# A change to a kernel

A Trainium2 kernel in raw Bass. Each change is traced through the code before it is run; then its result is given, and at the end why.

## The inputs

From the reference program:

~~~python
kernel_name = 'mk_gnn_preln_d2_gnn_r8_34df1c'
~~~

The reference program's inputs, by name, type and shape:

~~~text
x: float32 [12500, 128]
src: int32 [200000]
dst: int32 [200000]
edge_attr_128: float32 [200000, 128]
edge_weight1: float32 [200000, 1]
L0_gnn_eps: float32 [1]
L0_gnn_W1: float32 [128, 128]
L0_gnn_b1: float32 [128]
L0_gnn_W2: float32 [128, 128]
L0_gnn_b2: float32 [128]
L1_gnn_gamma: float32 [128]
L1_gnn_beta: float32 [128]
L1_gnn_Wt: float32 [256, 128]
L1_gnn_bt: float32 [128]
L1_gnn_Wq: float32 [128, 128]
L1_gnn_bq: float32 [128]
L1_gnn_Wk: float32 [128, 128]
L1_gnn_bk: float32 [128]
L1_gnn_Wv: float32 [128, 128]
L1_gnn_bv: float32 [128]
~~~

## The kernel

This version passes the check below. Parts that the changes do not touch are left out, as marked.

~~~python
from contextlib import ExitStack
import numpy as np
import concourse.bass as bass
from concourse import mybir
from concourse.alu_op_type import AluOpType as ALU
F32 = mybir.dt.float32
I32 = mybir.dt.int32
BF16 = mybir.dt.bfloat16
ACT = mybir.ActivationFunctionType
AX = mybir.AxisListType
P = 128
D = 128
N = 12500
E = 200000
WIN = 40
SUB = 2
BLOCK = P * SUB
BPC = 8
CHUNK = BPC * BLOCK
COLS = BPC * SUB
NCH = -(-E // CHUNK)
NBLK = NCH * BPC
QUADS = COLS // 4
CW = BPC * WIN
SPAN = 264
BIG = 1e30
FAR = 1e38
TILES = -(-(N + WIN) // P)
NP = TILES * P
PARTS = 4
WIDE = 96
QSPAN = SPAN - WIN + WIDE
NW = -(-(N + QSPAN) // P) * P
GT = 7
GROUPS = TILES // GT
GN = GT * P
HALF = GN // 2
PB = 112
KB = NBLK // PB
LN_EPS = 1e-5
SM_EPS = 1e-16
PEEL = 4
# ... lines 43 to 45 left out
MT = 2
MW = MT * P
# ... lines 48 to 50 left out
def wait(eng, sem, value):
    if isinstance(value, int) and value <= 0:
        return
    eng.wait_ge(sem, value)
def wait_alone(eng, ready, sem, value):
    if isinstance(value, int):
        wait(eng, sem, value)
        return
    value = eng.to_reg(value)
    eng.wait_ge(ready, 1)
    eng.wait_ge(sem, value)
def engine_loop(eng, start, end):
    return eng.bass.Fori(start, end, engines=[eng.engine], hint_back_edge=True, head_slot={eng.engine: 0})
# ... lines 64 to 69 left out
        self.last = base is None and n == NCH - 1
        self.at = n if base is None else None
# ... lines 72 to 83 left out
def over_stages(eng, step, deep=4, peel=PEEL, ahead=0):
    def at(base, n):
        step(*(Chunk(base, n - k) if base is not None or 0 <= n - k < NCH else None for k in range(-ahead, deep)))
    for n in range(peel):
        at(None, n)
    with engine_loop(eng, 0, (NCH - peel - 2) // 4) as i:
        for n in range(peel, peel + 4):
            at(i, n)
    for n in range(NCH - 2, NCH + deep - 1):
        at(None, n)
def bcast_mid(ap, shape):
    return ap.unsqueeze(2).to_broadcast(shape)
def build_gnn(nc, a):
    with ExitStack() as ctx:
        def sb(name, shape, dt=F32):
            return ctx.enter_context(nc.sbuf_tensor(name, shape, dt))
        h0 = nc.dram_tensor("h0_rows", [NP, D], F32, kind="Internal").ap()
        res = nc.dram_tensor("residual_rows", [NP, D], F32, kind="Internal").ap()
        arow = nc.dram_tensor("source_rows", [NP, D], F32, kind="Internal").ap()
        qk = nc.dram_tensor("qk_cols", [D, NW], F32, kind="Internal").ap()
        ck = nc.dram_tensor("qk_bias_cols", [1, NW], F32, kind="Internal").ap()
        fades = nc.dram_tensor("fades", [2, SPAN], F32, kind="Internal").ap()
        first = nc.dram_tensor("first_starts", [1, NBLK + NCH], F32, kind="Internal").ap()
        g = {
            "acc": sb("acc", [P, NW]),
            "ident": sb("ident", [P, P]),
            "ones": sb("ones", [P, P]),
            "iota": sb("iota", [P, WIN]),
# ... lines 112 to 116 left out
            "span": sb("span", [1, 1], I32),
            "spots": [sb("spots_first", [1, NCH]), sb("spots_later", [1, NCH])],
            "spot": sb("spot", [1, NCH]),
            "pos": sb("pos", [1, NCH], I32),
            "idx0": sb("idx0", [P, COLS], I32),
            "rows_init": sb("rows_init", [33, 1]),
            "ln_eps": sb("ln_eps", [P, 1]),
            "eps1": sb("eps1", [P, 1]),
            "spare": sb("spare", [1, 1]),
        }
        for k in ("weights_in", "spot_ready", "raw0_in", "start_out", "start_in", "cleared", "rows_ready", "edge_in"):
            g[k] = ctx.enter_context(nc.semaphore(k))
# ... lines 129 to 136 stand in the diff
    def sb(self, name, shape, dt=F32):
        return self.ctx.enter_context(self.nc.sbuf_tensor(f"{self.name}_{name}", shape, dt))
    def two(self, name, shape, dt=F32):
        return [self.sb(f"{name}{j}", shape, dt) for j in range(2)]
    def ps(self, name, shape=(P, 512)):
        return self.ctx.enter_context(self.nc.psum_tensor(f"{self.name}_{name}", list(shape), F32))
    def sem(self, name):
        s = self.ctx.enter_context(self.nc.semaphore(f"{self.name}_{name}"))
        self.sems.append(s)
        return s
    def sem2(self, name):
        return [self.sem(f"{name}_{j}") for j in range(2)]
    def renew(self):
        self.nc.gpsimd.dma_reset()
        self.done()
    def done(self):
        numbers = sorted(s.num for s in self.sems)
        at = 0
        while at < len(numbers):
            end = at
            while end + 1 < len(numbers) and numbers[end + 1] == numbers[end] + 1:
                end += 1
            self.nc.sync.sem_clear(range(numbers[at], numbers[end] + 1))
            at = end + 1
        self.nc.all_engine_barrier()
def head(nc, a, g, first, qk, ck, hs0, weights):
    with ExitStack() as ctx:
        st = Stage(nc, ctx, "head")
        iota_i = st.sb("iota_i", [P, WIN], I32)
        tiles_i = st.sb("tiles_i", [1, NCH], I32)
        zero = st.sb("zero", [P, NW - NP])
        zero_ready, pads_out, init_ready = st.sem("zero_ready"), st.sem("pads_out"), st.sem("init_ready")
        zeroed, identity_ready, iota_ready = st.sem("zeroed"), st.sem("identity_ready"), st.sem("iota_ready")
        eps_in, ones_ready, float_ready = st.sem("eps_in"), st.sem("ones_ready"), st.sem("float_ready")
        idx_in, acc_ready = st.sem("idx_in"), st.sem("acc_ready")
# ... lines 172 to 176 left out
        steps_i, steps = st.sb("steps_i", [1, NCH], I32), st.sb("steps", [1, NCH])
# ... lines 178 to 190 left out
        block = ctx.enter_context(nc.Block())
        @block.sync
        def _(sp):
            sp.dma_start(by_block[:, :, :], a["dst_blocks"].rearrange("(k p) e -> p k e", p=PB)).then_inc(blocks_in, 16)
            sp.dma_start(g["idx0"][:, :], a["src_chunks"][0:1].rearrange("a p k -> p (a k)")).then_inc(idx_in, 16)
            sp.dma_start(by_edge[:, :, :], a["dst_cols"].rearrange("p (b s) -> p b s", s=SUB)).then_inc(dst_in, 16)
            sp.dma_start(g["eps1"][:, :], a["eps"].to_broadcast([P, 1])).then_inc(eps_in, 16)
            for tile, rows in weights:
                sp.dma_start(tile[:, :], rows).then_inc(g["weights_in"], 16)
            sp.wait_ge(zero_ready, 1)
            sp.dma_start(qk[:, NP:NW], zero[:, :]).then_inc(pads_out, 16)
            sp.dma_start(ck[:, NP:NW], zero[0:1, :]).then_inc(pads_out, 16)
            sp.wait_ge(start_ready, 2)
            sp.dma_start(first, start[:, :]).then_inc(g["start_out"], 16)
            sp.wait_ge(pads_out, 32)
        @block.gpsimd
        def _(gp):
            gp.memset(g["ident"][:, :], 0.0).then_inc(zeroed, 1)
            gp.iota(iota_i[:, :], pattern=[[1, WIN]], base=0, channel_multiplier=0).then_inc(iota_ready, 1)
            gp.iota(tiles_i[:, :], pattern=[[P, NCH]], base=0, channel_multiplier=0).then_inc(iota_ready, 1)
            gp.iota(steps_i[:, :], pattern=[[MW, NCH]], base=0, channel_multiplier=0).then_inc(steps_ready, 1)
            gp.wait_ge(zeroed, 1)
            gp.affine_select(out=g["ident"][:, :], in_=g["ident"][:, :], compare_op=ALU.not_equal, fill=1.0,
                             base=0, pattern=[[-1, P]], channel_multiplier=1).then_inc(identity_ready, 1)
            gp.wait_ge(identity_ready, 1)
            gp.wait_ge(idx_in, 16)
            gather_chunk(gp, g["idx0"], a["x"], hs0, g["raw0_in"])
        @block.scalar
        def _(act):
            act.wait_ge(ones_ready, 1)
            act.activation(g["acc"][:, :], g["ones"][:, 0:1].to_broadcast([P, NW]), ACT.Copy, scale=0.0).then_inc(acc_ready, 1)
            act.wait_ge(acc_ready, 1)
        @block.vector
        def _(v):
# ... lines 225 to 287 left out
            v.tensor_tensor(g["span"][0:1, 0:1], widest[:, :], again[:, :], ALU.add).then_inc(judged, 1)
# ... lines 289 to 293 left out
        def _(pe):
            pe.wait_ge(identity_ready, 1)
            def turn(column, out, ready, turned):
                pe.wait_ge(ready, 1)
                for k in range(KB):
                    at = 512 * (k // 4) + PB * (k % 4)
                    mm = pe.matmul(out[0:1, at:at + PB], column[:, k:k + 1], g["ident"][0:PB, 0:PB], start=True, stop=True)
                mm.then_inc(turned, 1)
            turn(low, low_ps, low_ready, low_turned)
            turn(high, high_ps, high_ready, high_turned)
# ... lines 304 to 320 left out
    v.tensor_copy(g["spot"][:, :], g["spots"][1][:, :]).then_inc(w["tables"], 1)
# ... lines 322 to 329 left out
def spot(eng, reg, g, c):
    eng.load([reg], g["pos"][0:1, bass.ds(c, 1)])
    return eng.snap(reg, min_val=0, max_val=NP - MW)
# ... lines 333 to 343 left out
    return eng.snap(reg, min_val=0, max_val=N)
def inside(eng, reg):
    return eng.snap(reg, min_val=0, max_val=SPAN - WIN)
def moment_buffers(st, g, name, tiles=MT):
# ... lines 348 to 351 left out
def moments(v, x, m, s, c, tables, tiles=MT):
# ... lines 353 to 370 left out
def gather_chunk(gp, idx, rows, out, done, op=ALU.bypass, cols=range(COLS)):
# ... lines 372 to 374 left out
def gin_sweeps(nc, a, g, h0, first, res, arow, qk, ck):
    with ExitStack() as ctx:
        st = Stage(nc, ctx, "gin")
        W = {k: st.sb("w_" + k, [P, D]) for k in ("W1", "W2", "Wt", "Wq", "WkT", "b2", "bt")}
# ... lines 379 to 385 left out
        span = nc.values_load(g["span"][0:1, 0:1], min_val=0, max_val=N + WIN)
# ... lines 387 to 404 left out
        bank = [qk_bank, c_bank]
# ... lines 406 to 410 left out
        hot_ready, sums_ready, added = st.sem("hot_ready"), st.sem("sums_ready"), st.sem("added")
        s1, s2 = moment_sems(st, "s1"), moment_sems(st, "s2")
        xg_in, h_out = st.sem2("xg_in"), st.sem2("h_out")
        sg, sr, s0 = moment_sems(st, "sg"), moment_sems(st, "sr"), moment_sems(st, "s0")
# ... lines 415 to 419 left out
        weights_in, spot_ready = g["weights_in"], g["spot_ready"]
# ... lines 421 to 423 left out
        nc.vector.tensor_copy(g["spot"][:, :], g["spots"][0][:, :]).then_inc(spot_ready, 1)
# ... lines 425 to 427 left out
        for eng in (nc.tensor, nc.scalar, nc.vector):
# ... lines 429 to 431 left out
        one = lambda rows, G: rows[G:G + 1].rearrange("a p t d -> p (a t) d")
# ... lines 433 to 435 left out
        rows_at = lambda rows, at: rows[bass.ds(at, MW), :].rearrange("(t p) d -> p t d", p=P)
        with nc.Fori(0, span + 1, WIN):
            with nc.Block() as block:
# ... lines 439 to 483 left out
                def _(gp):
                    def step(f, bk, p1, p2, r4, a5):
                        if f and f.at != 0:
                            if f.at == 3:
                                gp.wait_ge(w["tables"], 7)
                            if f.at == RAW:
                                for u in range(2):
                                    gp.wait_ge(h_out[u], 16 * (GROUPS // 2))
                            wait(gp, idx_in[f.k], landed(f) // (16 * COLS) * 16 if f.at is not None else 16 * (f.g + (1 if f.k else 0)))
                            wait(gp, sums_ready, f.c - 3)
                            hold(gp, g, held, f.c - 1)
                            gather_chunk(gp, idx[f.k], a["x"] if f.at is not None and f.at < RAW else h0, hs[f.k], gathered[f.k])
                    over_stages(gp, step, 6, MID_PEEL)
                    gp.wait_ge(sums_ready, NCH - 1)
                    gather_chunk(gp, g["idx0"], a["x"], hs0, raw0_again)
                    gp.wait_ge(raw0_again, 16 * COLS)
# ... lines 500 to 554 left out
                    def step(f, bk, p1, p2, r4, a5):
                        if p2:
                            turn(p2)
                        if p1:
                            turn_own(p1)
                            first_product(p1)
                            second_product(p1)
                        if p2:
                            by_source(p2)
                            by_target(p2)
                        if bk:
                            add_rows(bk)
                    over_stages(pe, step, 6, MID_PEEL)
                @block.scalar
                def _(act):
# ... lines 570 to 574 left out
                    def node_rows(G):
# ... lines 576 to 578 left out
                        for t in range(GT):
                            act.activation(hg[u][:, t, :], xg[u][:, t, :], ACT.Relu, bias=m["shift"][:, t:t + 1],
                                           scale=m["rstd"][:, t:t + 1]).then_inc(hg_ready, 1)
                        act.wait_ge(hg_ready, (G + 1) * GT)
                        act.dma_start(one(h_groups, G), hg[u][:, :, :]).then_inc(h_out[u], 16)
                    def edge_rows(n):
                        deviation(act, mr, sr, n, g, COLS)
                        act.wait_ge(sr["shift"], n + 1)
                        for k in range(COLS):
                            act.activation(hs[n][:, k, :], hs[n][:, k, :], ACT.Relu, bias=mr["shift"][:, k:k + 1],
                                           scale=mr["rstd"][:, k:k + 1]).then_inc(rows_normed, 1)
                    def norm0(m):
                        wait(act, s0["shift"], m.c + 1)
                        wait(act, s["z_ps"], m.c)
                        for t in range(MT):
                            act.activation(h0n[:, t, :], x[m.j][:, t, :], ACT.Relu, bias=m0["shift"][:, t:t + 1],
                                           scale=m0["rstd"][:, t:t + 1]).then_inc(s["h0n"], 1)
# ... lines 596 to 603 left out
                    def affine(m):
                        wait(act, s["t_ps"], m.c + 1)
                        wait(act, s["q_ps"], m.c)
                        act.activation(hT[:, :], t_ps, ACT.Identity, bias=col["beta"][:, 0:1],
                                       scale=col["gamma"][:, 0:1]).then_inc(s["hT"], 1)
# ... lines 609 to 617 left out
                    def norm1(m):
                        wait(act, s1["shift"], m.c + 1)
                        wait(act, s["r"], m.c)
                        for t in range(MT):
                            act.activation(h2[:, t, :], x1[:, t, :], ACT.Relu, bias=m1["shift"][:, t:t + 1],
                                           scale=m1["rstd"][:, t:t + 1]).then_inc(s["h2"], 1)
                    def norm2(m):
                        wait(act, s2["shift"], m.c + 1)
                        wait(act, s["t_ps"], m.c)
                        for t in range(MT):
                            act.activation(hn[:, t, :], h2[:, t, :], ACT.Identity, bias=m2["shift"][:, t:t + 1],
                                           scale=m2["rstd"][:, t:t + 1]).then_inc(s["hn"], 1)
                    def step(f, bk, p1, p2, r4, a5):
                        if p1:
                            take_own(p1)
                            relu(p1)
                        if p2:
                            affine(p2)
                        if p1:
                            deviation(act, m1, s1, p1.c, g)
                        if p2:
                            query(p2)
                        if bk:
                            deviation(act, m0, s0, bk.c, g)
                        if p1:
                            norm1(p1)
                        if bk:
                            norm0(bk)
                        if p2:
                            key(p2)
                        if p1:
                            deviation(act, m2, s2, p1.c, g)
                            norm2(p1)
                        if bk and bk.at is not None and bk.at < RAW:
                            edge_rows(bk.at)
                        if f and f.at is not None and f.at < len(groups):
                            for G in groups[f.at]:
                                node_root(G)
                                if G > 0:
                                    node_rows(G - 1)
                            if G == GROUPS - 1:
                                node_rows(G)
                    over_stages(act, step, 6, MID_PEEL)
                @block.vector
                def _(v):
# ... lines 663 to 698 left out
                    def add_sums(bk):
                        load_bases(v, dve_regs, g, bk.c)
                        for b in range(BPC):
# ... lines 702 to 706 left out
                            wait(v, added, bk.c * BPC + b)
                            v.tensor_tensor(g["acc"][:, bass.ds(at, WIN)], g["acc"][:, bass.ds(at, WIN)],
                                            sums[bk.j][:, b * WIN:(b + 1) * WIN], ALU.add).then_inc(added, 1)
                    def step(f, bk, p1, p2, r4, a5):
# ... lines 711 to 717 left out
                        if p1:
                            wait(v, s["h2"], p1.c * MT)
# ... lines 720 to 724 left out
                        if bk:
                            wait(v, s["h0n"], bk.c * MT)
                            scales(v, m0, s0, bk.c)
                        if p1:
                            wait(v, s["hn"], p1.c * MT)
# ... lines 730 to 732 left out
                        if f and f.at is not None and f.at < len(groups):
# ... lines 734 to 737 left out
                            if G == GROUPS - 1:
                                node_scales(G)
                        if bk:
                            add_sums(bk)
                    over_stages(v, step, 6, MID_PEEL)
# ... lines 743 to 749 stand in the diff
        wgt = st.two("wgt", [P, COLS])
# ... lines 751 to 789 stand in the diff
        nc.sync.dma_start(g["start"][:, :], first).then_inc(start_in, 16)
# ... lines 791 to 803 stand in the diff
            with nc.Block() as block:
                @block.sync
                def _(sp):
                    def loads(f):
                        c, h, j = f.c, f.h, f.j
                        if f.at == 0:
                            sp.wait_ge(w["tables"], 7)
                        load_span(sp, sp_reg, g, c)
                        k, uses = f.two_before
                        if f.at != 0:
                            for q in range(QUADS):
                                wait(sp, gathered[k][q], 64 * uses)
                            sp.dma_start(idx[j][:, :], src[bass.ds(c, 1)].rearrange("a p k -> p (a k)")).then_inc(idx_in[j], 16)
                        for half in range(2):
                            wait(sp, s["pre_ps"], QUADS * (c - 1) + 2 * half + 2)
                            sp.dma_start(evT[half][:, :],
                                         a["edge_attr_cols"][bass.ds(c, 1), :, half * CHUNK // 2:(half + 1) * CHUNK // 2].rearrange(
                                             "a d e -> d (a e)")).then_inc(ev_in[half], 16)
                        wait(sp, s["attn"], c - 1)
                        sp.dma_start(wgt[j][:, :], a["wgt_cols"][:, bass.ds(c * COLS, COLS)]).then_inc(wgt_in[j], 16)
                        wait(sp, s["sc_q"], QUADS * (c - 1))
                        at = window(sp, sp_reg)
                        sp.dma_start(qw[j][:, :], qk[:, bass.ds(at, QSPAN)]).then_inc(qw_in[j], 16)
                        wait(sp, s["biased"], BPC * (c - 1))
                        at = window(sp, sp_reg)
                        sp.dma_start(cw[j][:, :], ck[:, bass.ds(at, SPAN)].to_broadcast([P, SPAN])).then_inc(qw_in[j], 16)
                    def spread_fade(bk):
# ... lines 831 to 842 stand in the diff
                        if f:
                            if f.at == 3:
                                gp.wait_ge(w["tables"], 7)
                            wait(gp, idx_in[f.j], 16 * (f.h + f.j))
                            wait(gp, s["t_used"], PARTS * (f.c - 3))
                            hold(gp, g, held, f.c)
                            for q in range(QUADS):
                                gather_chunk(gp, g["idx0"] if f.at == 0 else idx[f.j], arow, t[f.k], gathered[f.k][q],
                                             cols=range(4 * q, 4 * q + 4))
                    over_chunks(gp, step)
                @block.tensor
                def _(pe):
                    spread_starts(pe, g, w, capped, bank)
                    def turn_rows(f, q):
# ... lines 857 to 864 left out
                        pe.matmul(pre_ps[:, :], w_edge[:, :], evT[q // 2][:, 512 * (q % 2):512 * (q % 2 + 1)],
                                  start=False, stop=True, skip_group_check=True).then_inc(s["pre_ps"], 1)
                    def turn_gelu(f, q):
# ... lines 868 to 870 left out
                        for k in range(4):
                            mm = pe.transpose(t_ps[:, k * P:(k + 1) * P], tT[q % 2][:, k * P:(k + 1) * P], g["ident"][:, :])
                        mm.then_inc(s["t_ps"], 1)
                    def scores(f, q):
                        c, h, j = f.c, f.h, f.j
                        if q == 0:
                            wait(pe, qw_in[j], 32 * (h + 1))
                            wait(pe, s["biased"], BPC * c)
                        for n in range(4 * q, 4 * q + 4):
                            if n % SUB == 0:
                                off = inside(pe, pe_regs[f.k][n // SUB])
                            o = 512 * (n // half) + (n % half) * WIN
                            mm = pe.matmul(sc_ps[:, o:o + WIDE], tT[q % 2][:, (n % 4) * P:(n % 4 + 1) * P],
                                           qw[j][:, bass.ds(off, WIDE)], start=True, stop=True)
                        mm.then_inc(s["sc_q"], 1)
                    def turn_scores(bk):
                        c = bk.c
                        wait(pe, s["xm"], c + 1)
                        wait(pe, s["bm"], c)
                        for k in range(BPC // 2):
                            mm = pe.transpose(xm_bank[0:2 * WIN, k * P:(k + 1) * P], xm[:, k * 2 * WIN:(k + 1) * 2 * WIN],
                                              g["ident"][:, :])
                        mm.then_inc(s["xm_ps"], 1)
                    def spread_maxima(bk):
                        c = bk.c
                        wait(pe, s["bm"], c + 1)
                        wait(pe, s["below"], BPC * c)
                        for k in range(BPC // 2):
                            mm = pe.matmul(row_bank[0:1, k * 2 * WIN:(k + 1) * 2 * WIN], bm[:, k:k + 1],
                                           g["ident"][0:2 * WIN, 0:2 * WIN], start=True, stop=True)
                        mm.then_inc(s["bm_ps"], 1)
                    def spread_running(bk):
                        wait(pe, s["raised"], BPC * (bk.c + 1))
                        pe.matmul(row_bank[:, 0:SPAN], g["ones"][0:1, :], mnew[:, :], start=True, stop=True).then_inc(s["mnew_ps"], 1)
                    def sums(bk):
                        c, h, j = bk.c, bk.h, bk.j
                        wait(pe, s["t_sb"], QUADS * (c + 1))
                        wait(pe, s["e_hot"], c + 1)
                        wait(pe, s["added"], c)
                        wait(pe, s["sadded"], c)
                        pe.matmul(sum_ps[:, 0:QSPAN], zeros[0:1, 0:P], zeros[:, :], start=True, stop=True, skip_group_check=True)
                        pe.matmul(tot_ps[0:33, 0:SPAN], zeros[0:1, 0:33], zeros[:, 0:SPAN], start=True, stop=True, skip_group_check=True)
                        for b in range(BPC):
                            off = inside(pe, pe_regs[bk.k][b])
                            for k in range(b * SUB, (b + 1) * SUB):
                                mm = pe.matmul(sum_ps[:, bass.ds(off, WIDE)], t[bk.k][:, k, :], e_hot[j][:, k, :],
                                               start=False, stop=True, skip_group_check=True)
                            if (b + 1) % (BPC // PARTS) == 0:
                                mm.then_inc(s["t_used"], 1)
                        for b in range(BPC):
                            off = inside(pe, pe_regs[bk.k][b])
                            for k in range(b * SUB, (b + 1) * SUB):
# ... lines 923 to 934 stand in the diff
                            scores(f, 0)
                        if mid:
                            spread_maxima(mid)
                        if f:
                            turn_rows(f, 2)
                            turn_gelu(f, 1)
                            scores(f, 1)
                            turn_rows(f, 3)
                            turn_gelu(f, 2)
                            scores(f, 2)
                            turn_gelu(f, 3)
                            scores(f, 3)
                        if mid:
# ... lines 948 to 954 stand in the diff
                        wait(act, s["pre_ps"], QUADS * f.c + q + 1)
                        wait(act, s["t_ps"], QUADS * f.c + q - 1)
                        wait(act, s["sc_q"], QUADS * f.c + q - 1)
                        act.activation(tT[q % 2][:, :], pre_ps[:, :], ACT.Gelu).then_inc(s["tT_sb"], 1)
                    def copy_t(f, q):
                        wait(act, s["t_ps"], QUADS * f.c + q + 1)
                        act.activation(t[f.k][:, 4 * q:4 * q + 4, :].rearrange("p k d -> p (k d)"), t_ps[:, :],
                                       ACT.Copy).then_inc(s["t_sb"], 1)
                    def exps(bk):
                        c, h, j = bk.c, bk.h, bk.j
                        wait(act, s["mdiff"], c + 1)
                        wait(act, fade_out[1 - j], 16 * (h + j))
# ... lines 967 to 982 stand in the diff
                            copy_t(f, 2)
# ... lines 984 to 990 stand in the diff
                    by_b = lambda x: x.rearrange("p (b s) n -> p b s n", s=SUB)
                    win3 = lambda x: x.rearrange("p (b n) -> p b n", n=WIN)
                    def misses(f):
                        wait(v, s["masked"], f.c)
                        onehot_op(v, g, miss, f.c, ALU.not_equal).then_inc(s["miss"], 1)
                    def score(f):
                        c, h, j = f.c, f.h, f.j
                        load_offsets(v, block_regs, g, c)
                        for b in range(BPC):
# ... lines 1000 to 1005 left out
                            cols, o = slice(b * SUB, (b + 1) * SUB), 512 * (b * SUB // half) + b * SUB % half * WIN
                            v.tensor_tensor(biased[:, cols, :], sc_ps[:, o:o + SUB * WIN].rearrange("p (s n) -> p s n", s=SUB),
                                            cw[j][:, bass.ds(off, WIN)].unsqueeze(1).to_broadcast([P, SUB, WIN]),
                                            ALU.add).then_inc(s["biased"], 1)
                        wait(v, s["miss"], c + 1)
                        wait(v, s["biased"], BPC * (c + 1))
                        v.scalar_tensor_tensor(biased[:, :, :], miss[:, :, :], 0.0, biased[:, :, :],
                                               ALU.is_equal, ALU.mult).then_inc(s["prod"], 1)
                        wait(v, s["prod"], c + 1)
                        v.tensor_reduce(attn[:, :], biased[:, :, :], AX.X, ALU.add).then_inc(s["score"], 1)
                        wait(v, s["score"], c + 1)
                        wait(v, wgt_in[j], 16 * (h + 1))
# ... lines 1018 to 1024 stand in the diff
                        wait(v, s["masked"], c + 1)
                        wait(v, s["xm_ps"], c)
                        x = by_b(masked[j][:, :, :])
                        v.tensor_tensor(win3(xm[:, :]), x[:, :, 0, :], x[:, :, 1, :], ALU.max).then_inc(s["xm"], 1)
                    def add_sums(last):
                        c, h, j = last.c, last.h, last.j
                        load_span(v, last_reg, g, c)
# ... lines 1032 to 1037 stand in the diff
                        v.tensor_tensor(total, total, fade[j][32:33, :], ALU.mult).then_inc(s["sfaded"], 1)
                        wait(v, s["sums_ps"], c + 1)
                        wait(v, s["faded"], c + 1)
                        v.tensor_tensor(nodes, nodes, sum_ps[:, 0:SPAN], ALU.add).then_inc(s["added"], 1)
                        wait(v, s["sfaded"], c + 1)
                        v.tensor_tensor(total, total, tot_ps[32:33, 0:SPAN], ALU.add).then_inc(s["sadded"], 1)
                    def block_maxima(bk):
# ... lines 1045 to 1047 left out
                        v.tensor_reduce(bm[:, :], xm_bank[0:2 * WIN, :].rearrange("p (k e) -> p k e", e=P), AX.X,
                                        ALU.max).then_inc(s["bm"], 1)
                    def raise_maxima(bk):
                        c = bk.c
                        load_span(v, mid_reg, g, c)
                        top = rows[0:1, bass.ds(window(v, mid_reg), SPAN)]
# ... lines 1054 to 1056 left out
                        v.tensor_tensor(mnew[:, :], top, top, ALU.max).then_inc(s["mold"], 1)
                        for b in range(BPC):
                            some = mnew[0:1, bass.ds(inside(v, block_regs[b]), WIN)]
# ... lines 1060 to 1063 left out
                            v.tensor_tensor(some, some, row_bank[0:1, b * WIN:(b + 1) * WIN], ALU.max).then_inc(s["raised"], 1)
                        wait(v, s["raised"], BPC * (c + 1))
                        wait(v, s["fade"], c)
                        v.tensor_tensor(mdiff[:, :], top, mnew[:, :], ALU.subtract).then_inc(s["mdiff"], 1)
                        wait(v, s["mdiff"], c + 1)
                        v.tensor_tensor(top, top, mnew[:, :], ALU.max).then_inc(s["kept"], 1)
                    def below_maxima(bk):
                        c, h, j = bk.c, bk.h, bk.j
                        for b in range(BPC):
# ... lines 1073 to 1190 stand in the diff
    import concourse.bacc as bacc
    from concourse.bass_utils import run_bass_kernel_spmd
    pad = NCH * CHUNK - E
    def chunked(v, fill):
        v = np.concatenate([np.asarray(v).reshape(-1), np.full(pad, fill, np.asarray(v).dtype)])
        return v.reshape(NCH, BPC, P, SUB).transpose(0, 2, 1, 3)
    dst_pad = np.concatenate([np.asarray(dst), np.full(pad, N, np.asarray(dst).dtype)])
    cols = lambda v: np.ascontiguousarray(v.transpose(1, 0, 2, 3).reshape(P, NBLK * SUB))
    edges = np.pad(np.asarray(edge_attr_128), ((0, pad), (0, 0))).reshape(NCH, BPC, P, SUB, D)
    arrays = {
        "x": np.pad(np.asarray(x), ((0, NP - N), (0, 0))),
        "src_chunks": np.ascontiguousarray(chunked(src, 0).reshape(NCH, P, COLS)),
        "dst_cols": cols(chunked(dst, N)),
        "dst_blocks": dst_pad.reshape(NBLK, BLOCK),
        "wgt_cols": cols(chunked(edge_weight1, 0)),
        "edge_attr_cols": edges.transpose(0, 4, 1, 3, 2).reshape(NCH, D, CHUNK),
# ... lines 1207 to 1210 left out
        "Wv": L1_gnn_Wv, "bv": L1_gnn_bv,
# ... lines 1212 to 1216 left out
    a["out"] = nc.dram_tensor("out_rows", [NP, D], F32, kind="ExternalOutput").ap()
# ... lines 1218 to 1220 left out
~~~

## The check

Each version is built for the chip and then run in the instruction-level simulator with its race detector on. The run must end, and the outputs must be finite and agree with the reference within bounds. A version can fail by a data race, a semaphore race, a deadlock, NaN or inf, wrong values, a read of memory that it has not written, or a refusal by the build. The simulator fills memory that was never written with NaN and refuses most reads of bytes that still belong to an earlier tile. The race detector takes semaphore waits and drains, with what follows from them, as order. Queue order serves between TensorE's matmuls and transposes, except in the row-tile case below; on another engine it does not order a compute instruction's write after an earlier compute instruction's read, whatever the distance. It also counts as data races, when nothing orders them, two engines on one PSUM bank and 32-partition quadrant, reads included; two matmuls from different row tiles of one tiling mode into one bank and quadrant; and two Pool instructions in which different Q7 cores both read or both write the same 16 partitions, the cores being counted from each operand's start partition. A wait on an engine's compute instruction covers its earlier compute instructions. Most reads of SBUF or PSUM bytes last written under another tensor's name are refused, padding included.

## Change 1, to the kernel above

~~~diff
--- before.py
+++ after.py
@@ -129,8 +129,7 @@
         span = gin_sweeps(nc, a, g, h0, first, res, arow, qk, ck)
         with nc.sbuf_tensor("rows", [33, NW], F32) as rows:
             g["rows"] = rows
-            attention_sweeps(nc, a, g, arow, qk, ck, fades, first, span)
-            node_end(nc, a, g, res)
+            attention_sweeps(nc, a, g, arow, qk, ck, fades, first, res, span)
 class Stage:
     def __init__(self, nc, ctx, name):
         self.nc, self.ctx, self.name, self.sems = nc, ctx, name, []
@@ -743,7 +742,7 @@
                     v.wait_ge(added, NCH * BPC)
             st.renew()
         return span
-def attention_sweeps(nc, a, g, arow, qk, ck, fades, first, span):
+def attention_sweeps(nc, a, g, arow, qk, ck, fades, first, res, span):
     with ExitStack() as ctx:
         st = Stage(nc, ctx, "attention")
         acc, rows = g["acc"], g["rows"]
@@ -751,39 +750,47 @@
         idx = st.two("idx", [P, COLS], I32)
         t = [st.sb(f"t{k}", [P, COLS, D]) for k in range(4)]
         evT = [st.sb(f"evT{half}", [P, CHUNK // 2]) for half in range(2)]
-        w_edge = st.sb("w_edge", [P, D])
+        w_edge, wv, bv = st.sb("w_edge", [P, D]), st.sb("wv", [P, D + 1]), st.sb("bv", [33, D + 1])
+        rr, den, rden = st.two("rr", [P, MT, D]), st.sb("den", [P, MT]), st.sb("rden", [P, MT])
+        tc, lines = st.sb("tc", [P, MW]), st.sb("lines", [65, SPAN])
+        mnew, own_total, fade_row = lines[0:1, :], lines[32:33, 0:MW], lines[64:65, :]
         tT = st.two("tT", [P, 512])
         qw, cw = st.two("qw", [P, QSPAN]), st.two("cw", [P, SPAN])
         zeros = st.sb("zeros", [1, QSPAN], BF16)
         miss, attn = st.sb("miss", [P, COLS, WIN]), st.sb("attn", [P, COLS])
-        biased, below = st.sb("biased", [P, COLS, WIN]), st.sb("below", [P, COLS, WIN])
+        biased = st.sb("biased", [P, COLS, WIN])
         masked = st.two("masked", [P, COLS, WIN])
         xm = st.sb("xm", [P, CW])
         bm = st.sb("bm", [2 * WIN, BPC // 2])
-        mnew, mdiff = st.sb("mnew", [1, SPAN]), st.sb("mdiff", [1, SPAN])
-        fade_row, fade = st.sb("fade_row", [1, SPAN]), st.two("fade", [P, SPAN])
+        mdiff, fade = st.sb("mdiff", [1, SPAN]), st.two("fade", [P, SPAN])
         e_hot = st.two("e_hot", [P, COLS, WIDE])
         pre_ps, t_ps = st.ps("pre_ps"), st.ps("t_ps")
         sc_ps = st.ps("sc_q", (P, 1024))
         xm_bank, row_bank = st.ps("xm_bank"), st.ps("row_bank")
         sum_ps, tot_ps = st.ps("sum_ps"), st.ps("tot_ps")
         bank = [xm_bank, row_bank]
+        end_ps = sc_ps.rearrange("p (t n) -> p t n", t=MT)[:, :, 512 - D - 1:512]
         w = {"capped": st.sem("w_capped"), "tables": st.sem("w_tables"), "spread": st.sem("w_spread")}
         held = st.sem("held")
+        rr_in, o_out = st.sem2("rr_in"), st.sem2("o_out")
         idx_in, qw_in, fade_in, fade_out = (st.sem2(x) for x in ("idx_in", "qw_in", "fade_in", "fade_out"))
         gathered = [[st.sem(f"gathered_{k}_{q}") for q in range(QUADS)] for k in range(4)]
         ev_in, edge_in = st.sem2("ev_in"), g["edge_in"]
         wgt_in = st.sem2("wgt_in")
         names = ("pre_ps", "tT_sb", "t_ps", "t_sb", "sc_q", "miss", "biased", "prod", "score", "attn", "masked", "xm", "xm_ps",
                  "bm", "bm_ps", "mold", "raised", "mnew_ps", "mdiff", "kept", "fade", "below", "e_hot",
-                 "t_used", "sums_ps", "faded", "added", "sfaded", "sadded")
+                 "t_used", "sums_ps", "faded", "added", "sfaded", "sadded",
+                 "took", "end_ps", "den", "rden", "end_gelu", "end_sum")
         s = {k: st.sem("a_" + k) for k in names}
         src = a["src_chunks"]
         sp_reg, last_reg, mid_reg = (e.alloc_register(x) for e, x in (
             (nc.sync, "att_sp"), (nc.vector, "att_last"), (nc.vector, "att_mid")))
+        rr_reg, o_reg, end_reg = (e.alloc_register(x) for e, x in (
+            (nc.sync, "att_rr"), (nc.sync, "att_out"), (nc.scalar, "att_end")))
         block_regs = [nc.vector.alloc_register(f"att_block{b}") for b in range(BPC)]
         pe_regs = [[nc.tensor.alloc_register(f"att_pe{k}_{b}") for b in range(BPC)] for k in range(4)]
         half = COLS // 2
+        rows_at = lambda rows, at: rows[bass.ds(at, MW), :].rearrange("(t p) d -> p t d", p=P)
         start_in, cleared, rows_ready = g["start_in"], g["cleared"], g["rows_ready"]
         capped = t[3][0:1, :, :].rearrange("p k d -> p (k d)")[:, 0:NBLK + NCH]
         nc.sync.wait_ge(g["start_out"], 16)
@@ -791,13 +798,17 @@
         nc.scalar.activation(rows[:, :], g["ones"][0:33, 0:1].to_broadcast([33, NW]), ACT.Copy,
                              scale=g["rows_init"][:, 0:1]).then_inc(rows_ready, 1)
         nc.sync.dma_start(w_edge[:, :], a["Wt"][D:2 * D, :]).then_inc(edge_in, 16)
-        nc.tensor.wait_ge(edge_in, 16)
+        nc.sync.dma_start(wv[:, 0:D], a["Wv"]).then_inc(edge_in, 16)
+        nc.sync.dma_start(bv[32:33, 0:D], a["bv"].rearrange("(a d) -> a d", a=1)).then_inc(edge_in, 16)
+        nc.tensor.wait_ge(edge_in, 48)
         nc.vector.memset(acc[:, :], 0.0).then_inc(cleared, 1)
         nc.vector.memset(zeros[:, :], 0.0).then_inc(cleared, 1)
         for j in range(2):
             nc.vector.memset(e_hot[j][:, :, :], 0.0).then_inc(cleared, 1)
+        nc.vector.memset(wv[:, D:D + 1], 0.0).then_inc(cleared, 1)
+        nc.vector.memset(bv[32:33, D:D + 1], 1.0).then_inc(cleared, 1)
         nc.vector.tensor_copy(g["spot"][:, :], g["spots"][0][:, :]).then_inc(cleared, 1)
-        nc.vector.wait_ge(cleared, 5)
+        nc.vector.wait_ge(cleared, 7)
         nc.vector.wait_ge(rows_ready, 1)
         nc.vector.wait_ge(start_in, 16)
         with nc.Fori(0, span + 1, WIN):
@@ -831,12 +842,27 @@
                         c, h, j = bk.c, bk.h, bk.j
                         wait(sp, fade_out[j], 16 * (h + 1))
                         sp.dma_start(fade[j][:, :], fades[j:j + 1, :].to_broadcast([P, SPAN])).then_inc(fade_in[j], 16)
-                    def step(f, mid, late, last):
+                    def own_rows(e):
+                        at = spot(sp, rr_reg, g, e.c)
+                        wait_alone(sp, w["tables"], o_out[e.j], 16 * e.h)
+                        sp.dma_start(rr[e.j][:, :, :], rows_at(res, at)).then_inc(rr_in[e.j], 16)
+                    def store(e):
+                        at = spot(sp, o_reg, g, e.c)
+                        wait_alone(sp, w["tables"], o_out[1 - e.j], 16 * (e.h + e.j))
+                        wait(sp, s["end_sum"], e.c + 1)
+                        sp.dma_start(rows_at(a["out"], at), rr[e.j][:, :, :]).then_inc(o_out[e.j], 16)
+                    def step(f, mid, late, last, c4, c5, c6):
                         if f:
                             loads(f)
                         if last:
                             spread_fade(last)
-                    over_stages(sp, step)
+                        if c6:
+                            store(c6)
+                        if c5:
+                            own_rows(c5)
+                    over_stages(sp, step, 7, 2 * PEEL)
+                    for j in range(2):
+                        sp.wait_ge(o_out[j], 16 * (NCH // 2))
                 @block.gpsimd
                 def _(gp):
                     def step(f, bk):
@@ -923,12 +949,22 @@
                                 mm = pe.matmul(tot_ps[0:33, bass.ds(off, WIN)], g["ones"][:, 0:33], e_hot[j][:, k, 0:WIN],
                                                start=False, stop=True, skip_group_check=True)
                         mm.then_inc(s["sums_ps"], 1)
-                    def step(f, mid, late, last):
+                    def end_products(e):
+                        c = e.c
+                        wait(pe, s["took"], 2 * (c + 1))
+                        wait(pe, s["end_sum"], c)
+                        for k in range(MT):
+                            pe.matmul(end_ps[:, k, :], tc[:, k * P:(k + 1) * P], wv[:, :], start=True, stop=False)
+                            mm = pe.matmul(end_ps[:, k, :], own_total[:, k * P:(k + 1) * P], bv[32:33, :], start=False, stop=True)
+                        mm.then_inc(s["end_ps"], 1)
+                    def step(f, mid, late, last, e):
                         if f:
                             load_offsets(pe, pe_regs[f.k], g, f.c)
                             turn_rows(f, 0)
                         if mid:
                             turn_scores(mid)
+                        if e:
+                            end_products(e)
                         if f:
                             turn_rows(f, 1)
                             turn_gelu(f, 0)
@@ -948,7 +984,7 @@
                             spread_running(mid)
                         if late:
                             sums(late)
-                    over_stages(pe, step)
+                    over_stages(pe, step, 5)
                 @block.scalar
                 def _(act):
                     def gelu(f, q):
@@ -967,16 +1003,31 @@
                         act.activation(fade_row[:, :], mdiff[:, :], ACT.Exp).then_inc(s["fade"], 1)
                         wait(act, s["below"], BPC * (c + 1))
                         wait(act, s["sums_ps"], c - 1)
-                        act.activation(e_hot[j][:, :, 0:WIN], below[:, :, :], ACT.Exp).then_inc(s["e_hot"], 1)
+                        act.activation(e_hot[j][:, :, 0:WIN], masked[j][:, :, :], ACT.Exp).then_inc(s["e_hot"], 1)
                         wait(act, s["fade"], c + 1)
                         wait(act, fade_in[j], 16 * h)
                         wait(act, s["sadded"], c - 1)
                         act.dma_start(fades[j:j + 1, :], fade_row[:, :]).then_inc(fade_out[j], 16)
-                    def step(f, mid, late, last):
+                    def take(e):
+                        at = spot(act, end_reg, g, e.c)
+                        wait(act, s["end_ps"], e.c)
+                        wait(act, s["added"], e.c + 1)
+                        act.activation(tc[:, :], acc[:, bass.ds(at, MW)], ACT.Copy).then_inc(s["took"], 1)
+                        wait(act, s["sadded"], e.c + 1)
+                        act.activation(own_total[:, :], rows[32:33, bass.ds(at, MW)], ACT.Copy).then_inc(s["took"], 1)
+                    def end_gelu(e):
+                        wait(act, s["rden"], e.c + 1)
+                        for k in range(MT):
+                            act.activation(end_ps[:, k, 0:D], end_ps[:, k, 0:D], ACT.Gelu,
+                                           scale=rden[:, k:k + 1]).then_inc(s["end_gelu"], 1)
+                    def step(f, mid, late, last, e):
                         if f:
                             gelu(f, 0)
                             gelu(f, 1)
                             copy_t(f, 0)
+                        if e:
+                            end_gelu(e)
+                        if f:
                             gelu(f, 2)
                             copy_t(f, 1)
                             gelu(f, 3)
@@ -984,7 +1035,9 @@
                             copy_t(f, 3)
                         if mid:
                             exps(mid)
-                    over_stages(act, step)
+                        if last:
+                            take(last)
+                    over_stages(act, step, 5)
                 @block.vector
                 def _(v):
                     next_windows(v, g, w, capped, bank)
@@ -1018,7 +1071,7 @@
                         v.tensor_tensor(attn[:, :], attn[:, :], wgt[j][:, :],
                                         ALU.mult).then_inc(s["attn"], 1)
                         wait(v, s["attn"], c + 1)
-                        wait(v, s["below"], BPC * (c - 1))
+                        wait(v, s["e_hot"], c - 1)
                         v.scalar_tensor_tensor(masked[j][:, :, :], miss[:, :, :], -FAR,
                                                attn[:, :].unsqueeze(2).to_broadcast([P, COLS, WIN]),
                                                ALU.mult, ALU.add).then_inc(s["masked"], 1)
@@ -1032,6 +1085,7 @@
                         at = window(v, last_reg)
                         nodes, total = acc[:, bass.ds(at, SPAN)], rows[32:33, bass.ds(at, SPAN)]
                         wait(v, fade_in[j], 16 * (h + 1))
+                        wait(v, s["took"], 2 * c)
                         wait(v, s["added"], c)
                         v.tensor_tensor(nodes, nodes, fade[j][:, :], ALU.mult).then_inc(s["faded"], 1)
                         wait(v, s["sadded"], c)
@@ -1073,118 +1127,42 @@
                             off = inside(v, block_regs[b])
                             if b == 0:
                                 wait(v, s["mnew_ps"], c + 1)
-                                wait(v, s["e_hot"], c)
+                                wait(v, s["xm"], c + 1)
                             cols = slice(b * SUB, (b + 1) * SUB)
-                            v.tensor_tensor(below[:, cols, :], masked[j][:, cols, :],
+                            v.tensor_tensor(masked[j][:, cols, :], masked[j][:, cols, :],
                                             row_bank[:, bass.ds(off, WIN)].unsqueeze(1).to_broadcast([P, SUB, WIN]),
                                             ALU.subtract).then_inc(s["below"], 1)
-                    def step(f, mid, late, last):
+                    def end_inverse(e):
+                        c = e.c
+                        wait(v, s["end_gelu"], MT * c)
+                        wait(v, s["end_ps"], c + 1)
+                        v.tensor_scalar(den[:, :], end_ps[:, :, D], SM_EPS, None, ALU.add).then_inc(s["den"], 1)
+                        wait(v, s["den"], c + 1)
+                        v.reciprocal(rden[:, :], den[:, :]).then_inc(s["rden"], 1)
+                    def end_sum(e):
+                        wait(v, s["end_gelu"], MT * (e.c + 1))
+                        wait(v, rr_in[e.j], 16 * (e.h + 1))
+                        v.tensor_tensor(rr[e.j][:, :, :], end_ps[:, :, 0:D], rr[e.j][:, :, :], ALU.add).then_inc(s["end_sum"], 1)
+                    def step(f, mid, late, last, e):
                         if last:
                             add_sums(last)
+                        if e:
+                            end_inverse(e)
                         if f:
                             misses(f)
                         if mid:
                             block_maxima(mid)
                             raise_maxima(mid)
                             below_maxima(mid)
+                        if e:
+                            end_sum(e)
                         if f:
                             score(f)
-                    over_stages(v, step)
+                    over_stages(v, step, 5)
                     v.wait_ge(s["added"], NCH)
                     v.wait_ge(s["sadded"], NCH)
                     v.wait_ge(s["kept"], NCH)
             st.renew()
-def node_end(nc, a, g, res):
-    with ExitStack() as ctx:
-        st = Stage(nc, ctx, "node_end")
-        wv, bv = st.sb("wv", [P, D]), st.sb("bv_rows", [P, D])
-        tc, gl, rr, oo = (st.two("e_" + k, [P, GT, D]) for k in ("tc", "gl", "rr", "oo"))
-        sr = st.two("e_s", [1, GN])
-        num = st.two("e_num", [P, GT, D])
-        total, den, rden = st.two("e_total", [P, GT]), st.two("e_den", [P, GT]), st.two("e_rden", [P, GT])
-        pv = [st.ps(f"pv{u}", (P, 1024)) for u in range(2)]
-        pd = [st.ps(f"pd{u}") for u in range(2)]
-        names = ("tc", "sr", "pv", "total", "den", "rden", "num", "gl", "oo")
-        s = {k: st.sem("e_" + k) for k in names}
-        weights_in, r_in, o_out = st.sem("ew_in"), st.sem2("er_in"), st.sem2("eo_out")
-        r_rows = res.rearrange("(g t p) d -> g p t d", t=GT, p=P)
-        o_rows = a["out"].rearrange("(g t p) d -> g p t d", t=GT, p=P)
-        one = lambda rows, G: rows[bass.ds(G, 1)].rearrange("a p t d -> p (a t) d")
-        ctx.callback(st.done)
-        block = ctx.enter_context(nc.Block())
-        def pairs(eng, steps):
-            for f in steps:
-                for u in range(2):
-                    f(u, 0, u)
-            with engine_loop(eng, 1, GROUPS // 2) as i:
-                for f in steps:
-                    for u in range(2):
-                        f(2 * i + u, i, u)
-        @block.sync
-        def _(sp):
-            sp.dma_start(wv[:, :], a["Wv"]).then_inc(weights_in, 16)
-            sp.dma_start(bv[:, :], a["bv"].rearrange("(a d) -> a d", a=1).to_broadcast([P, D])).then_inc(weights_in, 16)
-            def load(G, i, u):
-                wait(sp, s["oo"], G - 1)
-                sp.dma_start(rr[u][:, :, :], one(r_rows, G)).then_inc(r_in[u], 16)
-            def store(G, i, u):
-                wait(sp, s["oo"], G + 1)
-                sp.dma_start(one(o_rows, G), oo[u][:, :, :]).then_inc(o_out[u], 16)
-            pairs(sp, [load, store])
-            for u in range(2):
-                sp.wait_ge(o_out[u], 16 * (GROUPS // 2))
-        @block.scalar
-        def _(act):
-            def take(G, i, u):
-                wait(act, s["pv"], G - 1)
-                act.activation(tc[u][:, :, :].rearrange("p t d -> p (t d)"), g["acc"][:, bass.ds(G * GN, GN)],
-                               ACT.Copy).then_inc(s["tc"], 1)
-                act.activation(sr[u][0:1, :], g["rows"][32:33, bass.ds(G * GN, GN)], ACT.Copy).then_inc(s["sr"], 1)
-            def gelu(G, i, u):
-                wait(act, s["num"], (G + 1) * GT)
-                wait(act, s["rden"], G + 1)
-                wait(act, s["oo"], G - 1)
-                for t in range(GT):
-                    act.activation(gl[u][:, t, :], num[u][:, t, :], ACT.Gelu,
-                                   scale=rden[u][:, t:t + 1]).then_inc(s["gl"], 1)
-            pairs(act, [take, gelu])
-        @block.tensor
-        def _(pe):
-            pe.wait_ge(weights_in, 32)
-            def products(G, i, u):
-                wait(pe, s["tc"], G + 1)
-                wait(pe, s["sr"], G + 1)
-                wait(pe, s["num"], (G - 1) * GT)
-                wait(pe, s["total"], G - 1)
-                for t in range(GT):
-                    pe.matmul(pv[u][:, t * P:(t + 1) * P], tc[u][:, t, :], wv[:, :], start=True, stop=True)
-                for t in range(GT):
-                    mm = pe.matmul(pd[u][:, t:t + 1], sr[u][0:1, t * P:(t + 1) * P], g["ones"][0:1, 0:1],
-                                   start=True, stop=True)
-                mm.then_inc(s["pv"], 1)
-            pairs(pe, [products])
-        @block.vector
-        def _(v):
-            def inverse(G, i, u):
-                wait(v, s["gl"], (G - 1) * GT)
-                wait(v, s["pv"], G + 1)
-                wait(v, s["num"], (G - 1) * GT)
-                v.tensor_copy(total[u][:, :], pd[u][:, 0:GT]).then_inc(s["total"], 1)
-                wait(v, s["total"], G + 1)
-                v.tensor_scalar(den[u][:, :], total[u][:, :], SM_EPS, None, ALU.add).then_inc(s["den"], 1)
-                wait(v, s["den"], G + 1)
-                v.reciprocal(rden[u][:, :], den[u][:, :]).then_inc(s["rden"], 1)
-            def bias(G, i, u):
-                for t in range(GT):
-                    v.scalar_tensor_tensor(num[u][:, t, :], bv[:, :], total[u][:, t:t + 1], pv[u][:, t * P:(t + 1) * P],
-                                           ALU.mult, ALU.add).then_inc(s["num"], 1)
-            def finish(G, i, u):
-                wait(v, s["gl"], (G + 1) * GT)
-                wait(v, r_in[u], 16 * (i + 1))
-                wait(v, o_out[u], 16 * i)
-                v.tensor_tensor(oo[u][:, :, :], gl[u][:, :, :], rr[u][:, :, :], ALU.add).then_inc(s["oo"], 1)
-            v.wait_ge(weights_in, 32)
-            pairs(v, [inverse, bias, finish])
 def kernel(x, src, dst, edge_attr_128, edge_weight1, L0_gnn_eps, L0_gnn_W1, L0_gnn_b1, L0_gnn_W2, L0_gnn_b2,
            L1_gnn_gamma, L1_gnn_beta, L1_gnn_Wt, L1_gnn_bt, L1_gnn_Wq, L1_gnn_bq, L1_gnn_Wk, L1_gnn_bk,
            L1_gnn_Wv, L1_gnn_bv):
~~~

### Trace

1. Hunks in order.
- `build_gnn`: the `node_end` call goes; `res` is passed to `attention_sweeps`.
- Buffers: new `wv` [128,129], `bv` [33,129], `rr` ×2, `den`, `rden`, `tc`, `lines` (holding `mnew` at partition 0, `own_total` at 32, `fade_row` at 64); `below` removed; `end_ps` is a view of `sc_ps`; ten new semaphores, three registers.
- Prologue: two more DMAs on `edge_in` (wait 48), two more memsets on `cleared` (wait 7).
- Sync: `own_rows`, `store`, depth 7, peel 8, final `o_out` waits.
- TensorE: `end_products`, depth 5.
- ScalarE: `exps` reads `masked[j]`; new `take`, `end_gelu`.
- VectorE: `score` waits on `e_hot`; `add_sums` waits on `took`; `below_maxima` works in place; new `end_inverse`, `end_sum`.
- `node_end` is deleted with its own semaphores.

2. Loop counts. NCH = ⌈200000/2048⌉ = 98. Peel 4: 4 + 23·4 = 96, the tail starts at 96. Peel 8: 8 + 22·4 = 96. At depth 5 the first loop trip has e = 0, and the new wait values (`end_sum` 0, `MT * c` 0) are not negative. `o_out[j]` ends at 16·49 = `16 * (NCH // 2)`. `edge_in` is 3·16 = 48; `cleared` has 7 increments. All agree.

3. Space and operands. Added per partition: 516 + 516 + 2048 + 16 + 1024 + 1056 = 5176 bytes. Removed: 2560 + 1056 + 1056 = 4672. Growth is about 500 bytes before padding; the total cannot be formed, since some buffers are left out. No PSUM tensor is added. The second matmul takes `own_total` and `bv[32:33, :]`, both starting at partition 32, a permitted row position. Each output is 129 fp32 columns inside one bank. `end_inverse` and `end_sum` each have one PSUM tensor input. `wv` and `bv[32]` are fully written, 128 columns by DMA and column 128 by memset; TensorE reaches them through `took`, which follows VectorE's `cleared` wait.

4. Where does `end_ps` lie? `[:, :, 512 - D - 1:512]` is columns 383–511 of each of the two banks of `sc_ps`. `scores` writes `o = 512 * (n // half) + (n % half) * WIN` over `WIDE`: highest 7·40 + 96 = 376. The bytes are disjoint, the banks are shared: quads 0–1 use bank 0, quads 2–3 bank 1, all 128 partitions. The Trainium skill, "PSUM — Partial Sum Buffer", states that two engines on one bank and quadrant collide even at disjoint columns, so every cross-engine pair on these banks needs order. The same page says a first matmul clears bits for the whole bank; the two matmuls of each `end_ps` group are adjacent and every score matmul has `start=True, stop=True`, so no open group is broken.

5. Pairs on the `sc_ps` banks at step n (f = n, mid = n−1, e = n−4).
- `end_products(n−4)` against VectorE's score reads of chunk n−1: `turn_scores(mid)` precedes it and has `wait(pe, s["xm"], c + 1)`; `xm` is produced after the `biased` reads, and a wait covers earlier instructions. Closed.
- `end_products(n−4)` against the previous `end_sum`: `wait(pe, s["end_sum"], c)`.
- `end_gelu` against `end_inverse`: `wait(act, s["rden"], e.c + 1)`, and `rden` follows `den`.
- `end_sum(n−4)` against `scores(n, ·)`: it follows `below_maxima(mid)`, whose `mnew_ps` wait is met by `spread_running`, after `scores(f, 3)` on TensorE. The next step's scores wait on `biased`, which VectorE raises after `end_sum`. Ordered both ways.
- `score(n)` reads against `end_gelu(n−4)`: `end_sum` waits `end_gelu` first.

6. Is `scores(n, 0)` ordered with `end_inverse(n−4)`? Take n = 4, e = 0. TensorE issues `end_products(0)`, raising `end_ps` to 1, then `turn_rows(4,1)`, `turn_gelu(4,0)`, `scores(4,0)`, which writes bank 0, columns 0–215. VectorE's `end_inverse(0)` waits `end_gelu` ≥ 0 and `end_ps` ≥ 1, then reads `end_ps[:, :, D]`, column 511 of both banks. Neither wait places it after `scores(4,0)`; the preceding `add_sums(1)` waits on `sums_ps` ≥ 2 from TensorE's step 3. In the other direction `scores(4,0)` waits `qw_in` and `biased` ≥ 32, the latter from VectorE's step 3, before `end_inverse(0)`. The `qw_in` loads wait `sc_q` ≥ 12, `attn` ≥ 3, `biased` ≥ 24, all older; Sync's first `store` comes at step 6. The waits of `turn_rows` and `turn_gelu` are left out; they are unchanged lines of a version that had no `den`, `rden` or `end_gelu` semaphore. The printed lines give no order: a TensorE write and a VectorE read on bank 0, all quadrants.

7. The same question for `end_gelu(0)`. ScalarE runs `gelu(4,0)`, `gelu(4,1)`, `copy_t(4,0)`, then `end_gelu(0)`. `gelu(4,1)` waits `sc_q` ≥ 16, which is chunk 3's last quad; `copy_t(4,0)` waits `t_ps` ≥ 17, raised by `turn_gelu(4,0)`, issued before `scores(4,0)`. So `end_gelu` is not placed after `scores(4,0)`. `scores(4,0)` needs only `tT[0]` from `gelu(4,0)`, earlier on ScalarE, so it is not placed after `end_gelu`. ScalarE's read and write of bank 0 are unordered with TensorE's write there; `scores(4,1)`, fed by `gelu(4,1)`, stands the same way. Bank 1 is safe here, as `scores(4,2)` needs `gelu(4,2)`, which follows `end_gelu`. The pattern repeats for n = 50 and up to n = 97; steps 98–101 have no f and are free of it.

8. In-place `masked`. `below_maxima` waits `xm` ≥ c+1, covering the earlier read. `score(c)` waits `e_hot` ≥ c−1, raised by `exps(c−2)`, the last reader of slot j. `exps` waits `below` ≥ 8(c+1). Nothing remains open.

9. `take`. It reads `acc` and `rows[32]` after `added` and `sadded` ≥ c+1; `add_sums(c+1)` waits `took` ≥ 2(c+1) before writing. `tc` and `own_total` are rewritten after `end_ps` ≥ c. `den` is rewritten after `end_gelu` ≥ 2c, which follows `rden`.

10. `rr` and deadlock. `own_rows(e)` waits `o_out[e.j]` ≥ 16·h, the store of e−2; `end_sum` waits `rr_in`; `store` waits `end_sum` and the previous store. `end_sum(e)` at VectorE step e+4 needs Sync step e+5, whose printed waits reach `pre_ps` of chunk e+4, `attn`, `sc_q` and `biased` of chunk e+3 and `end_sum` ≥ e. None depends on `end_sum(e)`. `add_sums` at step n needs `take` from ScalarE step n−1, which needs only step n−1 work. No cycle appears.

11. Values. Whether the rows at `spot` are final when `take` reads them, and whether all output rows are covered, depends on lines left out.

12. Weighing. No build refusal follows from the printed lines, though the SBUF margin is unknown. The earlier sweeps are untouched. The first fault met is the unordered use of `sc_ps` bank 0 at step 4: `scores(4,0)` on TensorE against `end_inverse(0)` on VectorE and `end_gelu(0)` on ScalarE. It is missing order, present on every schedule, and it precedes any comparison of values. The forecast is a data race by PSUM bank conflict.

Verdict before the run: it fails with a data race (chance of passing: 5 in 100).

### Result

The version failed with a data race.

~~~text
PsumBankConflict: PSUM bank conflict (core 0): PE WRITE(attention_sc_q) and the earlier DVE READ(attention_sc_q) both use PSUM bank 2, partitions 0-31, and nothing orders them: the earlier instruction is DVE instruction #3590 and engine PE is only synchronized with DVE instructions through #3585.
Prior Instruction I-11371 : DVE TensorScalarPtr wait:S[attention_a_end_ps]>=R[DVE_tmp_11341] out=[dt.float32@attention_den_set:[[2, 128], [1, 2]]] in=[dt.float32@attention_sc_q_set+511:[[1024, 128], [512, 2]], 0.0000000000000001] op0=AluOpType.add reverse0=False op1=AluOpType.bypass reverse1=False apply_transpose=False is_tensor_scalar_addr=False is_scalar_tensor_tensor=False is_tensor_tensor_scan=False negate_second_output=False  update:S[attention_a_den]++1
Current Instruction I-7907 :  PE Matmult out=[dt.float32@attention_sc_q_set:[[1024, 128], [1, 96]]] in=[dt.float32@attention_qw0_set:R[PE_tmp_7905][[320, 128], [1, 96]], dt.float32@attention_tT0_set:[[512, 128], [1, 128]]] start_tensor_calc=True stop_tensor_calc=True tile_size=(128, 128) tile_position=(0, 0) 
~~~

## Why change 1 failed

Another version passed the same check. Against the failing version (the hunks that bear on the fault; one other is left out):

~~~diff
--- before.py
+++ after.py
@@ -769,7 +769,7 @@
         xm_bank, row_bank = st.ps("xm_bank"), st.ps("row_bank")
         sum_ps, tot_ps = st.ps("sum_ps"), st.ps("tot_ps")
         bank = [xm_bank, row_bank]
-        end_ps = sc_ps.rearrange("p (t n) -> p t n", t=MT)[:, :, 512 - D - 1:512]
+        end_ps = xm_bank[:, 0:MT * (D + 1)].rearrange("p (t n) -> p t n", t=MT)
         w = {"capped": st.sem("w_capped"), "tables": st.sem("w_tables"), "spread": st.sem("w_spread")}
         held = st.sem("held")
         rr_in, o_out = st.sem2("rr_in"), st.sem2("o_out")
@@ -913,6 +913,7 @@
                         c = bk.c
                         wait(pe, s["xm"], c + 1)
                         wait(pe, s["bm"], c)
+                        wait(pe, s["end_sum"], c - 3)
                         for k in range(BPC // 2):
                             mm = pe.transpose(xm_bank[0:2 * WIN, k * P:(k + 1) * P], xm[:, k * 2 * WIN:(k + 1) * 2 * WIN],
                                               g["ident"][:, :])
@@ -963,14 +964,14 @@
                             turn_rows(f, 0)
                         if mid:
                             turn_scores(mid)
-                        if e:
-                            end_products(e)
                         if f:
                             turn_rows(f, 1)
                             turn_gelu(f, 0)
                             scores(f, 0)
                         if mid:
                             spread_maxima(mid)
+                        if e:
+                            end_products(e)
                         if f:
                             turn_rows(f, 2)
                             turn_gelu(f, 1)
@@ -1146,13 +1147,14 @@
                     def step(f, mid, late, last, e):
                         if last:
                             add_sums(last)
-                        if e:
-                            end_inverse(e)
                         if f:
                             misses(f)
                         if mid:
                             block_maxima(mid)
                             raise_maxima(mid)
+                        if e:
+                            end_inverse(e)
+                        if mid:
                             below_maxima(mid)
                         if e:
                             end_sum(e)
~~~

The rule comes from the Trainium skill, "PSUM — Partial Sum Buffer", and the message agrees: two engines on one bank and quadrant collide even at disjoint columns.

`end_ps` took columns 383–511 of both `sc_ps` banks. I-11371 is `end_inverse`'s `tensor_scalar` on `end_ps[:, :, D]` (offset 511, step 512). I-7907 is the first matmul of `scores(f, 0)`, columns 0–95 from `qw0` and `tT0`, likely chunk 4. Both follow `end_products`, and neither waits for the other. `wait(pe, s["biased"], BPC * c)` reaches only the previous step's `score`. That wait sufficed before the change, when `score` was the only printed reader of `sc_ps`.

The repair is a cure. `end_ps` moves to `xm_bank` columns 0–257, and that bank's users are chained:
- `end_products` now follows `spread_maxima`, whose `bm` wait covers `block_maxima`'s read.
- `end_inverse` waits on `end_ps` and now follows `block_maxima`; its old place would close a wait cycle (not run).
- `wait(pe, s["end_sum"], c - 3)` holds the next `turn_scores` until the previous step's `end_sum`.

The trace's second fault, `end_gelu` against `scores`, is absent from the passing version, since `end_ps` no longer shares `sc_ps`.

A chip is harmed whenever the two accesses overlap in time: that page reports status 1004 and mostly wrong data for colliding readers, here the denominator.

The trace in hindsight. Step 6 decided it, building on step 4's shared banks; it named the reported pair, `end_inverse` against `scores(n, 0)`. No step's conclusion was found false; step 6's remark that the earlier version had no `den` or `rden` semaphore holds only for its attention stage, as its `node_end` had both. The trace's "bank 0" counts within `sc_ps`; the message calls it bank 2.

Steps 6 and 7 rested on the left-out waits of `turn_rows` and `turn_gelu`. The message settles this for step 6: TensorE was synchronized only through #3585, and the read is #3590. Step 7's ScalarE conflict and its "Bank 1 is safe here" are not run. The space doubt of steps 3 and 12 is settled, as the build succeeded. Step 11's doubt on values is eased by the passing version, whose printed hunks do not touch `take`, in the simulator only.

To carry over. When a change places a new PSUM view in the spare columns of a bank already in use, list every instruction of every engine that touches that bank within one pipeline step. Each cross-engine pair that shares a 32-partition quadrant of it needs order in one direction or the other, such as a semaphore chain, since disjoint columns give no protection.
